# A change to a kernel

A Trainium2 kernel in Tile. Each change is traced through the code before it is run; then its result is given, and at the end why.

## The inputs

From the reference program:

~~~python
kernel_name = 'mk_sandwich_d1_jaxref_r4_adb6c4'
~~~

The reference program's inputs, by name, type and shape:

~~~text
L0_attn_hidden_states: float32 [4, 1024, 256]
L0_attn_attention_mask: float32 [4, 256]
L0_attn_rel_embeddings: float32 [128, 256]
L0_attn_Wq: float32 [256, 256]
L0_attn_bq: float32 [256]
L0_attn_Wk: float32 [256, 256]
L0_attn_bk: float32 [256]
L0_attn_Wv: float32 [256, 256]
L0_attn_bv: float32 [256]
L0_attn_Wo: float32 [256, 256]
L0_attn_bo: float32 [256]
L0_attn_ln_scale: float32 [256]
L0_attn_ln_bias: float32 [256]
L0_ffn_W1: float32 [8, 256, 1024]
L0_ffn_b1: float32 [8, 1024]
L0_ffn_W2: float32 [8, 1024, 256]
L0_ffn_b2: float32 [8, 256]
L0_ffn_Wr: float32 [256, 8]
L0_ffn_br: float32 [8]
~~~

## The kernel

This version passes the check below. Parts that the changes do not touch are left out, as marked.

~~~python
import math
from contextlib import ExitStack
import concourse.bass as bass
import concourse.tile as tile
from concourse import mybir
from concourse._compat import with_exitstack
F32 = mybir.dt.float32
AF = mybir.ActivationFunctionType
ALU = mybir.AluOpType
AX = mybir.AxisListType
PSUM = bass.MemoryType.PSUM
DRAM = bass.MemoryType.DRAM
P = 128
B, S, C = 4, 1024, 256
NH, D = 16, 16
HP = 32
NG = 4
GH = 4
NT = S // P
NTOK = B * S
SPAN = 64
E, FF = 8, 1024
NFC = FF // P
KC = C // P
W = 512
WIN = 3 * P
TW = 255
TC, TP = P, P
HI, LO = 55, 455
QB = 4
# ... lines 31 to 36 left out
SLOTS = E * NTOK + NTOK
I32 = mybir.dt.int32
SCALE = 1.0 / math.sqrt(D * 3)
# ... lines 40 to 47 left out
):
# ... lines 49 to 51 left out
    const = ctx.enter_context(tc.tile_pool(name="const", bufs=1))
    small = ctx.enter_context(tc.tile_pool(name="small", bufs=4))
    ident = const.tile([P, P], F32, name="ident")
# ... lines 55 to 57 left out
    hbm = ctx.enter_context(tc.tile_pool(name="hbm", bufs=1, space=DRAM))
    x1h = hbm.tile([NTOK + P, C], F32, name="x1h")
    x1a = hbm.tile([NTOK - S, C], F32, name="x1a")
    lists = hbm.tile([SLOTS, 1], I32, name="lists")
    b1h = hbm.tile([E, P, NFC], F32, name="b1h")
    dh = hbm.tile([E, C], F32, name="dh")
    rt = ctx.enter_context(tc.tile_pool(name="rt", bufs=1))
    def stats(agg, src):
        st = small.tile([P, 6], F32, name="st")
        nc.vector.bn_stats(out=st, in_=src)
        nc.vector.bn_aggr(out=agg, in_=st)
    def rsqrt(agg, n, eps):
        ve = small.tile([P, NT], F32, name="ve")
        rs = small.tile([P, NT], F32, name="rs")
        nc.vector.tensor_scalar(ve[:, :n], agg[:, :n, 1], eps, None, ALU.add)
        nc.gpsimd.tensor_tensor(rs[:, :n], ve[:, :n], half[:, :n], ALU.pow)
        return rs
    def normalize(dst, src, agg, rs, i):
        nc.vector.tensor_scalar(dst, src, agg[:, i, 0:1], rs[:, i : i + 1], ALU.subtract, ALU.mult)
    with ExitStack() as ax:
        wts = ax.enter_context(tc.tile_pool(name="wts", bufs=1))
        wq = wts.tile([P, KC, NG * P], F32, name="wq")
        wk = wts.tile([P, KC, NG * P], F32, name="wk")
        wv = wts.tile([P, KC, C], F32, name="wv")
        wo = wts.tile([P, KC, C], F32, name="wo")
        tab = wts.tile([P, NG, 2, TW + 1], F32, name="tab")
        bias = wts.tile([P, NG, 3], F32, name="bias")
        keep = wts.tile([P, 2], F32, name="keep")
        obb = wts.tile([P, 4, C], F32, name="obb")
        mask = wts.tile([P, 2, P], F32, name="mask")
        m4 = wts.tile([P, QB, P], F32, name="m4")
        p_u = ax.enter_context(tc.tile_pool(name="p_u", bufs=7, space=PSUM))
        p_v = ax.enter_context(tc.tile_pool(name="p_v", bufs=1, space=PSUM))
        xin = ax.enter_context(tc.tile_pool(name="xin", bufs=3))
# ... lines 92 to 104 stand in the diff
            agg = small.tile([P, NT, 2], F32, name="agg")
            for n in range(2):
                stats(agg[:, n, :], xt[:, n, :])
            begun[b, t] = xt, agg, rsqrt(agg, 2, 1e-5)
        def prep1(b, t):
            xt, agg, rs = begun[b, t]
            for n in range(2):
                normalize(xt[:, n, :], xt[:, n, :], agg, rs, n)
            begun[b, t] = xt
        def prep2(b, t):
            xt = begun.pop((b, t))
            if t == 0:
                xT[b] = xts.tile([P, KC, S], F32, name="xT")
            pm = unit()
            for n in range(2):
                for k in range(KC):
# ... lines 121 to 126 stand in the diff
            nc.sync.dma_start(out=xrh[r0 : r0 + 2 * P, :].rearrange("(t p) c -> p t c", p=P), in_=xt)
        wr = rt.tile([P, KC, E], F32, name="wr")
        brb = rt.tile([P, E], F32, name="brb")
        iota = rt.tile([P, E], F32, name="iota")
        ebase = rt.tile([P, E], F32, name="ebase")
        ones_m = rt.tile([P, P], F32, name="ones_m")
        before = rt.tile([P, P], F32, name="before")
        ids = rt.tile([P, B * NT], I32, name="ids")
        count = rt.tile([P, E], F32, name="count")
        rb = rt.tile([P, E * NFC], F32, name="rb")
        drow = rt.tile([E, C], F32, name="drow")
        dsum = rt.tile([P, C], F32, name="dsum")
        four = rt.tile([P, E], F32, name="four")
        num_e = rt.tile([P, E], F32, name="num_e")
# ... lines 141 to 161 stand in the diff
            nc.gpsimd.memset(dsum, 0.0)
            for e in range(E):
                nc.vector.tensor_reduce(four[:, e : e + 1], ident[:, e::HP], AX.X, ALU.add)
            nc.vector.tensor_scalar(num_e, iota, float(E), None, ALU.add)
# ... lines 166 to 257 stand in the diff
                        pm, lhsT=posk[:, g * P : (g + 1) * P], rhs=hot[:, n, :], start=True, stop=True
# ... lines 259 to 329 stand in the diff
            gs, ts = slice(g * P, (g + 1) * P), slice(t, t + 512)
            if (n, what) not in proj:
                for m in ("q",) if what == "q" else ("k", "k_hi"):
                    proj[n, m] = qkp.tile([P, S - 2 * P if m == "k_hi" else S], F32, name=m)
            w = wq if what == "q" else wk
            pm = unit()
            for kc in range(KC):
                nc.tensor.matmul(pm, lhsT=w[:, kc, gs], rhs=xT[b][:, kc, ts], start=(kc == 0), stop=(kc == KC - 1))
            if what == "q":
                nc.scalar.activation(proj[n, "q"][:, ts], pm, AF.Identity, bias=bias[:, g, 0:1], scale=SCALE)
            else:
                tl = min(t + 512, S - 2 * P)
                nc.scalar.activation(
                    proj[n, "k_hi"][:, t:tl], pm[:, : tl - t], AF.Identity, bias=bias[:, g, 1:2], scale=keep[:, 0:1]
                )
                nc.scalar.activation(proj[n, "k"][:, ts], pm, AF.Identity, bias=bias[:, g, 2:3], scale=keep[:, 1:2])
        vals = {}
        def values(b, t):
            if t == 0:
                vals[b] = []
                for g in range(NG):
                    v = vp.tile([P, NT, GH, VW], F32, name="v")
                    nc.gpsimd.memset(v[:, :, :, D:], 0.0)
                    nc.gpsimd.memset(v[:, :, :, D : D + 1], 1.0)
                    vals[b].append(v)
            pm = unit()
            for j in range(2):
                for kc in range(KC):
                    nc.tensor.matmul(
                        pm[:, j * C : (j + 1) * C], lhsT=xT[b][:, kc, (t + j) * P : (t + j + 1) * P],
                        rhs=wv[:, kc, :], start=(kc == 0), stop=(kc == KC - 1),
                    )
            for j in range(2):
                for g in range(NG):
                    nc.vector.tensor_tensor(
                        vals[b][g][:, t + j, :, :D],
                        pm[:, j * C + g * GH * D : j * C + (g + 1) * GH * D].rearrange("p (h e) -> p h e", e=D),
# ... lines 367 to 373 stand in the diff
            us = [unit() for _ in range(GH)]
            for m, src in enumerate(("q", "k")):
                for h in range(GH):
                    r = h * HP
                    nc.tensor.matmul(
# ... lines 379 to 397 stand in the diff
                    w = near[u, m][:, h, (0, 2 * P)[m] : (P, 3 * P)[m]]
                    nc.vector.scalar_tensor_tensor(w, mask[:, m, :], ends[u][:, m, h : h + 1], w, ALU.mult, ALU.add)
        kept, most = {}, {}
        def runs(i):
            x0 = max(i - 1, 0)
            z = min(i + 2, NT)
            xs = [(x0, z, False)]
            if x0 + 4 > NT:
                xs.insert(0, (NT - 4, x0, True))
            else:
                xs.insert(0, (z, x0 + 4, False))
            lo, hi = min(x0, NT - 4), x0 + 4
            ys = []
            if lo > 0:
                ys.append((0, lo, True))
            if hi < NT:
                ys.append((hi, NT, False))
            return xs, ys
        banks = {}
        def turn_x(u):
            n, i = divmod(u, NT)
            a, z = max(i - 1, 0), min(i + 2, NT)
            us = banks["x", u] = [unit() for _ in range(GH)]
            for h in range(GH):
                for c in range(a, z):
                    at = (i - c + 1) * P
                    nc.tensor.matmul(
                        us[h][:, (c - a) * P : (c - a + 1) * P], lhsT=near[u - i + c, 1][:, h, at : at + P], rhs=ident,
                        start=(c == a), stop=False, is_transpose=True,
                    )
        def first_x(u):
# ... lines 429 to 431 left out
            xs, _ = runs(i)
            us = banks.pop(("x", u))
            for c0, c1, small_k in xs:
                for h in range(GH):
                    r = h * HP
                    at = 0 if c0 == a else nw
# ... lines 438 to 445 left out
        def near_x(u, h0, h1):
            n, i = divmod(u, NT)
            a, z = max(i - 1, 0), min(i + 2, NT)
            nw, w0 = (z - a) * P, (a - i + 1) * P
            us, sn, mx = banks["n", u], kept[u], most[u]
            for h in range(h0, h1):
                nc.vector.tensor_tensor_reduce(
                    out=sn[:, h, w0 : w0 + nw], in0=us[h][:, :nw], in1=near[u, 0][:, h, w0 : w0 + nw],
                    scale=1.0, scalar=-3.0e38, op0=ALU.add, op1=ALU.max, accum_out=mx[:, h, 0:1],
                )
                nc.vector.tensor_reduce(mx[:, h, 1:2], us[h][:, nw:], AX.X, ALU.max)
        def first_y(u):
# ... lines 458 to 460 left out
            _, ys = runs(i)
            us = [unit() for _ in range(GH)]
            at = 0
# ... lines 464 to 488 left out
        def turn_near(blk, c):
            n, qb = divmod(blk, NQ)
            t0 = qb * QB
            us = banks["s", blk, c] = [unit() for _ in range(GH)]
            a, z = max(c - 1, t0), min(c + 2, t0 + QB)
            for h in range(GH):
                for t in range(a, z):
                    at = (c - t + 1) * P
                    nc.tensor.matmul(
                        us[h][:, (t - t0) * P : (t - t0 + 1) * P], lhsT=kept[n * NT + t][:, h, at : at + P], rhs=ident,
                        start=(t == a), stop=False, is_transpose=True,
                    )
        def second(blk, c):
# ... lines 502 to 521 left out
            pt = ptp.tile([P, GH, 512], F32, name="pt")
# ... lines 523 to 526 left out
        def attend(blk, c, pt, first, last):
# ... lines 528 to 535 left out
            sv = two.tile([P, 512], F32, name="sv")
            nc.scalar.copy(sv, pv)
            tails.append((blk, sv))
        tails = []
        def divide(blk, sv):
# ... lines 541 to 543 left out
                ctxs[b] = ctp.tile([P, NT, C], F32, name="ctx")
# ... lines 545 to 557 left out
        def others(e):
            w2 = []
            for n in range(2):
                w2.append(ctp.tile([P, NFC // 2, C], F32, name="w2", tag="o", bufs=2))
                nc.sync.dma_start(
                    out=w2[n], in_=w2_d[e, n * FF // 2 : (n + 1) * FF // 2].rearrange("(f p) c -> p f c", p=P)
                )
            lift = small.tile([P, NFC, HP], F32, name="lift", bufs=2)
            nc.vector.memset(lift, 0.0)
            nc.vector.tensor_copy(lift[:, :, :E], rb[:, e * NFC : (e + 1) * NFC].unsqueeze(2).to_broadcast([P, NFC, E]))
            nc.vector.memset(lift[:, :, e : e + 1], 0.0)
            begun[e] = w2, lift
        def others2(e):
            w2, lift = begun.pop(e)
            pm = unit()
            for f in range(NFC):
                r = f % 4 * HP
                nc.tensor.matmul(
                    pm[r : r + HP, :C], lhsT=lift[:, f, :], rhs=w2[f // 4][:, f % 4, :], start=(f < 4), stop=(f >= 4)
                )
            nc.vector.tensor_tensor(dsum, dsum, pm[:, :C], ALU.add)
            if e == E - 1:
                pm = unit()
                nc.tensor.matmul(pm[:E, :C], lhsT=four, rhs=dsum, start=True, stop=True)
                nc.vector.tensor_tensor(drow, drow, pm[:E, :C], ALU.add)
                nc.sync.dma_start(out=dh, in_=drow)
        queue, late, fetched = [], [], {}
        def fetch(b, hf, what, places=None):
            for t in range(0, NT // 2, 2):
                if (b, hf, t, what) not in fetched:
                    w = fetched[b, hf, t, what] = places.pop(0) if places else xin.tile([P, 2, C], F32, name="xt")
# ... lines 589 to 689 left out
            def place():
                pm = unit()
                pk = pm[:, : HT * E]
                nc.tensor.matmul(pk, lhsT=before, rhs=lg.rearrange("p n e -> p (n e)"), start=True, stop=False)
                nc.tensor.matmul(pk, lhsT=ones_m, rhs=acc.rearrange("p n e -> p (n e)"), start=False, stop=True)
                nc.vector.tensor_tensor(
                    acc, pk.rearrange("p (n e) -> p n e", e=E), ebase.unsqueeze(1).to_broadcast([P, HT, E]), ALU.add
                )
                nc.vector.tensor_tensor(acc, acc, lg, ALU.mult)
                sl = small.tile([P, HT], F32, name="sl")
                nc.vector.tensor_reduce(sl, acc, AX.X, ALU.add)
                si = small.tile([P, HT], I32, name="si")
                nc.vector.tensor_copy(si, sl)
                keep_["si"] = si
# ... lines 704 to 749 left out
        def spread(part):
# ... lines 751 to 763 left out
            base = blk_p.tile([P, E], F32, name="base")
# ... lines 765 to 771 left out
        def slots(part):
            cum, base = sized[part]
            n = NBS[part]
            hot = blk_p.tile([P, n, E + 1], F32, name="hot", bufs=1)
# ... lines 776 to 778 left out
            one = blk_p.tile([P, n, E], F32, name="one", bufs=1)
            nc.vector.tensor_tensor(one, hot[:, :, :E], hot[:, :, 1:], ALU.subtract)
            at = hot[:, :, :E]
# ... lines 782 to 795 left out
        def begin(i):
            part, j = (0, i) if i < NF else (1, i - NF)
            both, res = found[part]
            at = nc.sync.value_load(res[0:1, 0, j : j + 1], min_val=0, max_val=E * NTOK)
# ... lines 800 to 802 left out
        def weights(i):
# ... lines 804 to 810 left out
            if i % 4 == 0:
                tiles = (
                    stg.tile([P, GH, 2, TW + 1], F32, name="stage").rearrange("p h m w -> p (h m w)"),
# ... lines 814 to 816 left out
                tiles = [ptp.tile([P, GH, 512], F32, name="pt").rearrange("p h q -> p (h q)") for _ in range(2)]
# ... lines 818 to 884 left out
        def close(i):
# ... lines 886 to 888 left out
            nc.vector.tensor_tensor(y, y, v["x"], ALU.add)
            nc.gpsimd.indirect_dma_start(
                out=out_r, out_offset=bass.IndirectOffsetOnAxis(ap=v["it"][:, 0:1], axis=0),
                in_=y, in_offset=None, bounds_check=NTOK - 1, oob_is_err=False,
            )
        NU = B * NG * NT
        ORDER = {0: list(range(NT)), 1: [(3 + c) % NT for c in range(NT)]}
        pend = []
        def where(blk, m):
            return blk, ORDER[blk % NQ][m]
        def keys(blk, m):
            c = ORDER[blk % NQ][m]
            pend.append((blk, c, second(blk, c), m == 0, m == NT - 1))
        def sums(keep):
            if len(pend) > keep:
                attend(*pend.pop(0))
        def extras(u):
            n, i = divmod(u, NT)
# ... lines 907 to 925 stand in the diff
        def ahead(u, f, lag):
            n, i = divmod(u, NT)
# ... lines 928 to 945 stand in the diff
                f(*args)
        def one_late():
            if late:
                f, *args = late.pop(0)
                f(*args)
        started = []
        def start(i):
            for j in range(len(started), min(i + 1, NB)):
                if j >= NF:
                    if queue or late:
                        break
                    begin(j)
                gather(j)
                started.append(j)
        def fetch_last():
            places = []
            for _ in range(2):
                w = ring.tile([P, GH, WIN], F32, name="qpos", bufs=2).rearrange("p h w -> p (h w)")
# ... lines 964 to 966 left out
        EARLY = {
            (NU - 3, 1): [(weights, 0)],
            (NU - 2, 2): [(start, 2)],
            (NU - 1, 2): [(measure, 0), (measure, 1), (center, 0)],
            (NU, 0): [(weights, 1)],
            (NU, 1): [(turn_in, 0)],
            (NU, 2): [(center, 1), (layer1, 0)],
            (NU + 1, 0): [(fetch_last,)],
            (NU + 1, 1): [(turn_in, 1), (measure, 2), (start, 4)],
            (NU + 1, 2): [(layer2, 0)],
            (NU + 2, 1): [(center, 2)],
            (NU + 2, 2): [(layer1, 1), (close, 0)],
            (NU + 3, 0): [(weights, 2)],
            (NU + 3, 1): [(turn_in, 2), (measure, 3), (start, 5)],
            (NU + 3, 2): [(layer2, 1)],
        }
        def early(u, place):
            for f, *args in EARLY.get((u, place), []):
                f(*args)
        for u in range(NU + QB):
# ... lines 987 to 1004 stand in the diff
                    near_x(u, 2, GH)
# ... lines 1006 to 1047 stand in the diff
                if one:
# ... lines 1049 to 1084 stand in the diff
            sums(0)
        divide(*tails.pop(0))
        weights(3)
        weights(4)
        for i in range(2, NB):
            if i + 1 < NB:
                center(i + 1)
            layer1(i)
            close(i - 1)
            slot()
            if i + 3 < NB:
                while len(started) <= i + 3:
                    slot()
                    if not queue:
                        one_late()
# ... lines 1100 to 1124 left out
def _constants():
# ... lines 1126 to 1132 left out
    gmask = np.zeros((P, NG), np.float32)
# ... lines 1134 to 1143 left out
def kernel(**inputs):
# ... lines 1145 to 1151 left out
    for name, a in given.items():
        arrays[f"in_{name}_dram"] = a
        args.append(nc.dram_tensor(f"in_{name}_dram", a.shape, mybir.dt.from_np(a.dtype), kind="ExternalInput").ap())
# ... lines 1155 to 1159 left out
~~~

## The check

Each version is built for the chip and then run in the instruction-level simulator with its race detector on. The run must end, and the outputs must be finite and agree with the reference within bounds. A version can fail by a data race, a semaphore race, a deadlock, NaN or inf, wrong values, a read of memory that it has not written, or a refusal by the build. The simulator fills memory that was never written with NaN and refuses most reads of bytes that still belong to an earlier tile. Tile gives a tile its slot at its first write; tiles of one tag take their slots in the order in which the code first writes them, while other ready work may be reordered; a deadlock over slots is found when the kernel is built.

## Change 1, to the kernel above

~~~diff
--- before.py
+++ after.py
@@ -92,13 +92,15 @@
         xts = ax.enter_context(tc.tile_pool(name="xts", bufs=1))
         dram = ax.enter_context(tc.tile_pool(name="dram", bufs=1, space=DRAM))
         xrh = dram.tile([NTOK, C], F32, name="xrh")
-        shifts = [[dram.tile([P, GH, W], F32, name=f"shift{n}{m}") for m in range(2)] for n in range(3)]
+        shifts = [dram.tile([P + 1, GH, 2, W], F32, name=f"shift{n}") for n in range(3)]
         def unit():
             return p_u.tile([P, 512], F32, name="u")
         xT = {}
         begun = {}
-        def load(b, t, pool=xin):
-            xt = begun[b, t] = pool.tile([P, 2, C], F32, name="xt")
+        def load(b, t, xt=None):
+            if xt is None:
+                xt = xin.tile([P, 2, C], F32, name="xt")
+            begun[b, t] = xt
             nc.sync.dma_start(out=xt, in_=x_t[b][:, t : t + 2, :])
         def prep(b, t):
             xt = begun[b, t]
@@ -121,6 +123,11 @@
                     at = (k * 2 + n) * P
                     nc.tensor.transpose(pm[:, at : at + P], xt[:, n, k * P : (k + 1) * P], ident)
             nc.scalar.copy(xT[b][:, :, t * P : (t + 2) * P], pm.rearrange("p (k t) -> p k t", k=KC))
+            begun[b, t] = xt
+            if b:
+                prep3(b, t)
+        def prep3(b, t):
+            xt = begun.pop((b, t))
             for n in range(2):
                 nc.gpsimd.tensor_tensor(xt[:, n, :], xt[:, n, :], obb[:, 0, :], ALU.add)
             r0 = (b * NT + t) * P
@@ -141,21 +148,28 @@
         steps = rt.tile([P, B * NT], F32, name="steps")
         behind_t = rt.tile([P, B * NT], F32, name="behind_t")
         ahead_t = rt.tile([P, B * NT], F32, name="ahead_t")
-        def route_setup(sp):
+        ax.enter_context(tc.manual_schedule())
+        ctp = ax.enter_context(tc.tile_pool(name="ctp", bufs=1))
+        two = ax.enter_context(tc.tile_pool(name="two", bufs=3))
+        hot = ctp.tile([P, 2, W], F32, name="hot", tag="o", bufs=2)
+        mix = ctp.tile([P, 2, NG, P], F32, name="mix", tag="o", bufs=2)
+        wT = ctp.tile([P, NG, 2, KC, P], F32, name="wT", tag="ctx")
+        posk = two.tile([P, NG * P], F32, name="posk", tag="sv")
+        relT = rt.tile([P, KC, P], F32, name="relT")
+        bk_row = two.tile([1, NH, HP], F32, name="bk_row", tag="sv")
+        x6 = two.tile([P, 2, C], F32, name="x6", tag="sv")
+        row = rt.tile([P, 5], F32, name="row")
+        far = rt.tile([P, 2, NG, 3], F32, name="far")
+        gmask = rt.tile([P, NG], F32, name="gmask")
+        rows = rt.tile([P, 3], F32, name="rows")
+        def load_routes():
             nc.sync.dma_start(out=wr, in_=wr_d.rearrange("(k p) e -> p k e", p=P))
             nc.sync.dma_start(out=brb, in_=br_d.partition_broadcast(P))
             nc.sync.dma_start(out=iota, in_=iota_d)
+        def route_setup():
             nc.vector.tensor_scalar(ebase, iota, float(E), float(NTOK), ALU.add, ALU.mult)
             nc.gpsimd.affine_select(
                 out=before, in_=ones_m, pattern=[[1, P]], compare_op=ALU.is_gt, fill=0.0, base=0, channel_multiplier=-1
-            )
-            nc.gpsimd.affine_select(
-                out=mask[:, 0, :], in_=ones_m, pattern=[[-1, P]], compare_op=ALU.is_ge, fill=0.0,
-                base=TC - P, channel_multiplier=1,
-            )
-            nc.gpsimd.affine_select(
-                out=mask[:, 1, :], in_=ones_m, pattern=[[1, P]], compare_op=ALU.is_ge, fill=0.0,
-                base=3 * P - 1 - TP - TW, channel_multiplier=-1,
             )
             nc.gpsimd.iota(ids, pattern=[[P, B * NT]], base=0, channel_multiplier=1)
             nc.gpsimd.memset(count, 0.0)
@@ -166,92 +180,83 @@
             nc.gpsimd.iota(steps, pattern=[[1, B * NT]], base=0, channel_multiplier=0, allow_small_or_imprecise_dtypes=True)
             nc.vector.tensor_scalar(behind_t, steps, float(TB), None, ALU.mult)
             nc.vector.tensor_scalar(ahead_t, behind_t, float(TB), None, ALU.add)
-            pad = sp.tile([P, SLOTS // P], I32, name="pad")
+            pad = blk_p.tile([P, SLOTS // P], I32, name="pad", bufs=1)
             nc.gpsimd.memset(pad, NTOK)
             nc.sync.dma_start(out=lists.rearrange("(p n) o -> p (n o)", p=P), in_=pad)
-        def clear(sp):
-            zero = sp.tile([P, GH, W - TW - P], F32, name="zero")
-            nc.gpsimd.memset(zero, 0.0)
-            for pair in shifts:
-                for dt, c0 in zip(pair, (TC, TP)):
-                    nc.sync.dma_start(out=dt[:, :, :c0], in_=zero[:, :, :c0])
-                    nc.sync.dma_start(out=dt[:, :, c0 + TW :], in_=zero[:, :, : W - TW - c0])
-            nc.sync.dma_start(out=x1h[NTOK:, :], in_=zero[:, :2, :P])
+        def others_tiles(sp):
+            return sp[: E * NFC, :P], sp[:E, P : P + C], sp[:, P + C : P + C + E * NFC]
+        def others_load(sp):
+            b1r, b2r, _ = others_tiles(sp)
+            nc.sync.dma_start(out=b1r, in_=b1_d.rearrange("e (f p) -> (e f) p", p=P))
+            nc.sync.dma_start(out=b2r, in_=b2_d)
         def others_setup(sp):
-            b1r = sp.tile([E * NFC, P], F32, name="b1r")
-            nc.sync.dma_start(out=b1r, in_=b1_d.rearrange("e (f p) -> (e f) p", p=P))
-            b2r = sp.tile([E, C], F32, name="b2r")
-            nc.sync.dma_start(out=b2r, in_=b2_d)
+            b1r, b2r, b1c = others_tiles(sp)
             pm = unit()
             nc.tensor.transpose(pm[:, : E * NFC], b1r, ident[: E * NFC, : E * NFC])
-            b1c = sp.tile([P, E * NFC], F32, name="b1c")
             nc.vector.tensor_copy(b1c, pm[:, : E * NFC])
-            nc.sync.dma_start(out=b1h.rearrange("e p f -> p e f"), in_=b1c.rearrange("p (e f) -> p e f", e=E))
             nc.vector.tensor_scalar(rb, b1c, 0.0, None, ALU.max)
             pm = unit()
             nc.tensor.matmul(pm[:E, :C], lhsT=ones_m[:E, :E], rhs=b2r, start=True, stop=True)
             nc.vector.tensor_copy(drow, pm[:E, :C])
+        def others_store(sp):
+            b1c = others_tiles(sp)[2]
+            nc.sync.dma_start(out=b1h.rearrange("e p f -> p e f"), in_=b1c.rearrange("p (e f) -> p e f", e=E))
         with tc.tile_pool(name="setup", bufs=1) as sp:
             relr = sp.tile([P, C], F32, name="relr")
+            raw = sp.tile([P, 2, KC, C], F32, name="raw")
+            brow = sp.tile([1, 2, C], F32, name="brow")
+            zero = sp.tile([P, W - TW], F32, name="zero")
+            bq_row = sp.tile([1, NH, HP], F32, name="bq_row")
+            bcol = rt.tile([P, 2, NG], F32, name="bcol")
             nc.sync.dma_start(out=relr, in_=rel_d)
-            raw = sp.tile([P, 2, KC, C], F32, name="raw")
             nc.sync.dma_start(out=raw[:, 1], in_=wk_d.rearrange("(k p) c -> p k c", p=P))
-            brow = sp.tile([1, 2, C], F32, name="brow")
-            for n, d in enumerate((bq_d, bk_d)):
+            for n, d in ((1, bk_d), (0, bq_d)):
                 nc.sync.dma_start(out=brow[:, n, :], in_=d.rearrange("(o c) -> o c", o=1))
-            hot = sp.tile([P, 2, W], F32, name="hot")
+            load(0, 0)
             nc.sync.dma_start(out=hot[:, 0, :], in_=hotc_d)
             nc.sync.dma_start(out=hot[:, 1, :], in_=hotp_d)
-            gmask = sp.tile([P, NG], F32, name="gmask")
             nc.sync.dma_start(out=gmask, in_=gmask_d)
             nc.sync.dma_start(out=raw[:, 0], in_=wq_d.rearrange("(k p) c -> p k c", p=P))
-            for t in range(0, NT, 2):
-                load(0, t, sp if t == 6 else xin)
-            for n, d in enumerate((bo_d, lns_d, lnb_d, bv_d)):
-                nc.sync.dma_start(out=obb[:, n, :], in_=d.partition_broadcast(P))
+            load(0, 2)
+            def clear(n):
+                nc.sync.dma_start(
+                    out=shifts[n][:P, :, :, : W - TW].rearrange("p h m w -> p (h m) w"),
+                    in_=zero.unsqueeze(1).to_broadcast([P, 2 * GH, W - TW]),
+                )
+                nc.sync.dma_start(out=shifts[n][P : P + 1, 0, 0, :1], in_=zero[:1, :1])
             nc.gpsimd.memset(ones_m, 1.0)
-            for w in (wk, wq):
-                nc.gpsimd.memset(w, 0.0)
-            nc.gpsimd.memset(m4, 0.0)
-            for n, w in ((1, wk), (0, wq)):
-                nc.vector.tensor_copy(
-                    w.rearrange("p k (h e) -> p k h e", e=HP)[:, :, :, :D],
-                    raw[:, n].rearrange("p k (h e) -> p k h e", e=D),
-                )
-            ones = ones_m[0:1, :]
-            bpad = sp.tile([1, 2, NH, HP], F32, name="bpad")
-            nc.vector.memset(bpad, 0.0)
-            for n in range(2):
-                nc.vector.tensor_copy(bpad[:, n, :, :D], brow[:, n, :].rearrange("p (h e) -> p h e", e=D))
-            bflat = bpad.rearrange("o n h e -> o n (h e)")
-            bcol = sp.tile([P, 2, NG], F32, name="bcol")
-            pm = unit()
-            for n in range(2):
-                for g in range(NG):
-                    nc.tensor.matmul(
-                        pm[:, n * NG + g : n * NG + g + 1], lhsT=bflat[:, n, g * P : (g + 1) * P],
-                        rhs=ones[:, 0:1], start=True, stop=True,
-                    )
-            nc.vector.tensor_copy(bcol.rearrange("p n g -> p (n g)"), pm[:, : 2 * NG])
-            row = sp.tile([P, 5], F32, name="row")
+            nc.gpsimd.memset(wk, 0.0)
+            nc.gpsimd.memset(zero, 0.0)
+            nc.gpsimd.memset(wq, 0.0)
+            for w in (bk_row, bq_row):
+                nc.vector.memset(w, 0.0)
             for j in range(5):
                 nc.vector.tensor_reduce(row[:, j : j + 1], ident[:, D + j :: HP], AX.X, ALU.add)
             nc.vector.tensor_scalar(keep[:, 0:1], row[:, 3:4], -1.0, 1.0, ALU.mult, ALU.add)
             nc.vector.tensor_scalar(keep[:, 1:2], row[:, 2:3], -1.0, 1.0, ALU.mult, ALU.add)
-            relT = sp.tile([P, KC, P], F32, name="relT")
-            pm = unit()
-            for k in range(KC):
-                nc.tensor.transpose(pm[:, k * P : (k + 1) * P], relr[:, k * P : (k + 1) * P], ident)
-            nc.vector.tensor_copy(relT.rearrange("p k t -> p (k t)"), pm[:, :C])
-            posk = sp.tile([P, NG * P], F32, name="posk")
-            pm = unit()
-            for k in range(KC):
-                nc.tensor.matmul(pm, lhsT=relT[:, k, :], rhs=wk[:, k, :], start=(k == 0), stop=False)
-            nc.tensor.matmul(pm, lhsT=ones, rhs=bflat[:, 1, :], start=False, stop=True)
-            nc.vector.tensor_copy(posk, pm)
-            far = sp.tile([P, 2, NG, 2], F32, name="far")
-            mix = sp.tile([P, 2, NG, P], F32, name="mix")
-            for g in range(NG):
+            nc.vector.tensor_tensor(rows[:, 0:1], row[:, 2:3], row[:, 3:4], ALU.add)
+            for j in range(2):
+                nc.vector.tensor_tensor(rows[:, 1 + j : 2 + j], row[:, j : j + 1], row[:, 4:5], ALU.add)
+            for n in range(2):
+                nc.vector.tensor_copy(mix[:, n], ident.unsqueeze(1).to_broadcast([P, NG, P]))
+            def widen(n, w):
+                nc.vector.tensor_copy(
+                    w.rearrange("p k (h e) -> p k h e", e=HP)[:, :, :, :D],
+                    raw[:, n].rearrange("p k (h e) -> p k h e", e=D),
+                )
+            def turn_w(g, n, w):
+                pm = unit()
+                for k in range(KC):
+                    nc.tensor.transpose(pm[:, k * P : (k + 1) * P], w[:, k, g * P : (g + 1) * P], ident)
+                nc.scalar.copy(wT[:, g, n].rearrange("p k c -> p (k c)"), pm[:, :C])
+            def key_pos(g0, g1):
+                pm = unit()
+                n = (g1 - g0) * P
+                for k in range(KC):
+                    nc.tensor.matmul(pm[:, :n], lhsT=relT[:, k, :], rhs=wk[:, k, g0 * P : g1 * P], start=(k == 0), stop=False)
+                nc.tensor.matmul(pm[:, :n], lhsT=ones, rhs=bflat[1][:, g0 * P : g1 * P], start=False, stop=True)
+                nc.scalar.copy(posk[:, g0 * P : g1 * P], pm[:, :n])
+            def columns(g):
                 for n, (c0, hi, lo, sc) in enumerate(((TC, HI, LO, 1.0), (TP, LO, HI, SCALE))):
                     pm = unit()
                     nc.tensor.matmul(
@@ -259,71 +264,80 @@
                     )
                     nc.vector.tensor_scalar(far[:, n, g, 0:1], pm[:, hi : hi + 1], sc, None, ALU.mult)
                     nc.vector.tensor_scalar(far[:, n, g, 1:2], pm[:, lo : lo + 1], sc, None, ALU.mult)
-                    nc.vector.tensor_scalar(
-                        tab[:, g, n, :TW], pm[:, c0 : c0 + TW], sc, far[:, n, g, 1:2], ALU.mult, ALU.subtract
-                    )
-                    nc.vector.tensor_tensor(tab[:, g, n, TW:], far[:, n, g, 0:1], far[:, n, g, 1:2], ALU.subtract)
-                    nc.vector.tensor_copy(mix[:, n, g, :], ident)
                     for j in range(2):
                         nc.vector.tensor_scalar(
                             mix[:, n, g, D + 2 * n + j :: HP], gmask, far[:, n, g, j : j + 1], None, ALU.mult
                         )
-            for t in range(0, NT, 2):
-                prep(0, t)
-                prep1(0, t)
-                prep2(0, t)
-            turned = {}
-            for n, w in enumerate((wq, wk)):
-                for g in range(NG):
-                    pm = unit()
+                    nc.vector.tensor_scalar(far[:, n, g, 2:3], pm[:, lo : lo + 1], -sc, None, ALU.mult)
+                    nc.scalar.activation(tab[:, g, n, :TW], pm[:, c0 : c0 + TW], AF.Identity, bias=far[:, n, g, 2:3], scale=sc)
+                    nc.vector.tensor_tensor(tab[:, g, n, TW:], far[:, n, g, 0:1], far[:, n, g, 1:2], ALU.subtract)
+            def bias_rows():
+                pm = unit()
+                for n in range(2):
+                    for g in range(NG):
+                        nc.tensor.matmul(
+                            pm[:, n * NG + g : n * NG + g + 1], lhsT=bflat[n][:, g * P : (g + 1) * P],
+                            rhs=ones[:, 0:1], start=True, stop=True,
+                        )
+                nc.vector.tensor_copy(bcol.rearrange("p n g -> p (n g)"), pm[:, : 2 * NG])
+            def fold(g):
+                pm = unit()
+                for n in range(2):
                     for k in range(KC):
-                        nc.tensor.transpose(pm[:, k * P : (k + 1) * P], w[:, k, g * P : (g + 1) * P], ident)
-                    wT = turned[n, g] = sp.tile([P, KC, P], F32, name="wT", bufs=2 * NG)
-                    nc.scalar.copy(wT.rearrange("p k c -> p (k c)"), pm[:, :C])
-            for n, w in enumerate((wq, wk)):
-                for g in range(NG):
-                    pm = unit()
-                    for k in range(KC):
-                        nc.tensor.matmul(
-                            pm[:, k * P : (k + 1) * P], lhsT=turned[n, g][:, k, :], rhs=mix[:, n, g, :], start=True, stop=True
-                        )
+                        at = (n * KC + k) * P
+                        nc.tensor.matmul(pm[:, at : at + P], lhsT=wT[:, g, n, k, :], rhs=mix[:, n, g, :], start=True, stop=True)
+                for n, w in enumerate((wq, wk)):
                     at = D + 2 * n
                     nc.vector.tensor_copy(
                         w[:, :, g * P : (g + 1) * P].rearrange("p k (h e) -> p k h e", e=HP)[:, :, :, at : at + 2],
-                        pm[:, :C].rearrange("p (k h e) -> p k h e", k=KC, e=HP)[:, :, :, at : at + 2],
+                        pm[:, n * C : (n + 1) * C].rearrange("p (k h e) -> p k h e", k=KC, e=HP)[:, :, :, at : at + 2],
                     )
-            pm = unit()
-            for n in range(2):
-                for g in range(NG):
-                    nc.tensor.matmul(
-                        pm[:, n * NG + g : n * NG + g + 1], lhsT=mix[:, n, g, :], rhs=bcol[:, n, g : g + 1],
-                        start=True, stop=True,
-                    )
-            for g in range(NG):
-                nc.vector.tensor_scalar(bias[:, g, 0:1], pm[:, g : g + 1], SCALE, row[:, 2:3], ALU.mult, ALU.add)
-                nc.vector.tensor_tensor(bias[:, g, 0:1], bias[:, g, 0:1], row[:, 3:4], ALU.add)
+                pm = unit()
+                for n in range(2):
+                    nc.tensor.matmul(pm[:, n : n + 1], lhsT=mix[:, n, g, :], rhs=bcol[:, n, g : g + 1], start=True, stop=True)
+                nc.vector.tensor_scalar(bias[:, g, 0:1], pm[:, 0:1], SCALE, rows[:, 0:1], ALU.mult, ALU.add)
                 for j in range(2):
                     nc.vector.tensor_scalar(
-                        bias[:, g, 1 + j : 2 + j], pm[:, NG + g : NG + g + 1], keep[:, j : j + 1], row[:, j : j + 1],
-                        ALU.mult, ALU.add,
+                        bias[:, g, 1 + j : 2 + j], pm[:, 1:2], keep[:, j : j + 1], rows[:, 1 + j : 2 + j], ALU.mult, ALU.add
                     )
-                    nc.vector.tensor_tensor(bias[:, g, 1 + j : 2 + j], bias[:, g, 1 + j : 2 + j], row[:, 4:5], ALU.add)
-            nc.sync.dma_start(out=wv, in_=wv_d.rearrange("(k p) c -> p k c", p=P))
-            route_setup(sp)
-            nc.sync.dma_start(out=wo, in_=wo_d.rearrange("(k p) c -> p k c", p=P))
-            others_setup(sp)
-            clear(sp)
-        ax.enter_context(tc.manual_schedule())
-        ctp = ax.enter_context(tc.tile_pool(name="ctp", bufs=1))
-        two = ax.enter_context(tc.tile_pool(name="two", bufs=3))
+            ones = ones_m[0:1, :]
+            bflat = [w.rearrange("o h e -> o (h e)") for w in (bq_row, bk_row)]
+            pm = unit()
+            for k in range(KC):
+                nc.tensor.transpose(pm[:, k * P : (k + 1) * P], relr[:, k * P : (k + 1) * P], ident)
+            nc.scalar.copy(relT.rearrange("p k t -> p (k t)"), pm[:, :C])
+            widen(1, wk)
+            for n, w in ((1, bk_row), (0, bq_row)):
+                nc.vector.tensor_copy(w[:, :, :D], brow[:, n, :].rearrange("p (h e) -> p h e", e=D))
+            turn_w(0, 1, wk)
+            key_pos(0, 1)
+            prep(0, 0)
+            bias_rows()
+            columns(0)
+            prep1(0, 0)
+            widen(0, wq)
+            prep(0, 2)
+            turn_w(0, 0, wq)
+            prep2(0, 0)
+            prep1(0, 2)
+            prep2(0, 2)
+            fold(0)
+            for n in range(3):
+                clear(n)
+                if n == 0:
+                    load(0, 4)
+                    load(0, 6, x6)
+                    nc.sync.dma_start(out=wv, in_=wv_d.rearrange("(k p) c -> p k c", p=P))
+                    for n_, d in ((3, bv_d), (0, bo_d)):
+                        nc.sync.dma_start(out=obb[:, n_, :], in_=d.partition_broadcast(P))
+            nc.sync.dma_start(out=x1h[NTOK:, :], in_=zero[:, :C])
         stg = ax.enter_context(tc.tile_pool(name="stg", bufs=1))
+        ptp = ax.enter_context(tc.tile_pool(name="ptp", bufs=2))
         blk_p = ax.enter_context(tc.tile_pool(name="blk", bufs=4))
         qkp = ax.enter_context(tc.tile_pool(name="qkp", bufs=2))
         vp = ax.enter_context(tc.tile_pool(name="vp", bufs=NG + 1))
         ring = ax.enter_context(tc.tile_pool(name="ring", bufs=4))
-        ptp = ax.enter_context(tc.tile_pool(name="ptp", bufs=2))
         pv = p_v.tile([P, 512], F32, name="pv")
-        nc.vector.memset(pv, 0.0)
         proj = {}
         def project(n, what, t):
             b, g = divmod(n, NG)
@@ -367,7 +381,7 @@
                         obb[:, 3, g * GH * D : (g + 1) * GH * D].rearrange("p (h e) -> p h e", e=D), ALU.add,
                     )
         near, ends = {}, {}
-        def tables(u):
+        def tables(u, place=None):
             n, i = divmod(u, NT)
             g = n % NG
             ts = slice(i * P, (i + 1) * P)
@@ -379,19 +393,26 @@
                         us[h][:, m * (TW + 1) : (m + 1) * (TW + 1)], lhsT=proj[n, src][r : r + HP, ts],
                         rhs=tab[r : r + HP, g, m, :], start=True, stop=True,
                     )
-            st = stg.tile([P, GH, 2, TW + 1], F32, name="stage")
+            if place is None:
+                place = stg.tile([P, GH, 2, TW + 1], F32, name="stage").rearrange("p h m w -> p (h m w)")
+            st = place.rearrange("p (h m w) -> p h m w", h=GH, m=2)
             for h in range(GH):
                 nc.scalar.copy(st[:, h].rearrange("p m w -> p (m w)"), us[h][:, : 2 * (TW + 1)])
-            en = small.tile([P, 2, GH], F32, name="ends")
+            en = small.tile([P, 2, GH], F32, name="ends", bufs=6)
             nc.gpsimd.tensor_copy(en, st[:, :, :, TW].rearrange("p h m -> p m h"))
             ends[u] = en
-            for m, c0 in ((1, TP), (0, TC)):
-                nc.sync.dma_start(out=shifts[u % 3][m][:, :, c0 : c0 + TW], in_=st[:, :, m, :TW])
+            for m0, m1 in ((1, 2), (0, 1)) if u < QB else ((0, 2),):
+                nc.sync.dma_start(out=shifts[u % 3][:P, :, m0:m1, W - TW :], in_=st[:, :, m0:m1, :TW])
         def skewed(u, m):
-            dt = shifts[u % 3][m]
+            dt = shifts[u % 3]
+            i = u % NT
+            c0, c1 = (P if i == 0 else 0), (2 * P if i == NT - 1 else WIN)
             near[u, m] = nr = ring.tile([P, GH, WIN], F32, name=("qpos", "kpos")[m], bufs=(2, 4)[m])
-            skew = bass.AP(tensor=dt.tensor, offset=dt.offset + P - 1, ap=[[GH * W - 1, P], [W, GH], [1, WIN]])
-            nc.sync.dma_start(out=nr, in_=skew)
+            skew = bass.AP(
+                tensor=dt.tensor, offset=dt.offset + m * W + W - TW - 1 + c0,
+                ap=[[2 * GH * W - 1, P], [2 * W, GH], [1, c1 - c0]],
+            )
+            nc.sync.dma_start(out=nr[:, :, c0:c1], in_=skew)
         def mend(u, m):
             if u % NT != (0, NT - 1)[m]:
                 for h in range(GH):
@@ -907,19 +928,20 @@
             b, g = divmod(n, NG)
             if u >= NU:
                 return
-            if u % 3 == 1 and u // 3 < E:
-                others(u // 3)
-            if u % 3 == 0 and 1 <= u // 3 <= E:
-                others2(u // 3 - 1)
+            setup_rest(u)
+            if u % 3 == 0 and 2 <= u // 3 < E + 2:
+                others(u // 3 - 2)
+            if u % 3 == 2 and 2 <= u // 3 < E + 2:
+                others2(u // 3 - 2)
             if g == 0 and i < 4 and b:
                 values(b, 2 * i)
             if n + 1 < NU // NT:
-                if i == 4:
+                if i == 3:
                     project(n + 1, "q", 0)
                     project(n + 1, "k", 0)
+                elif i == 4:
+                    project(n + 1, "k", 512)
                 elif i == 5:
-                    project(n + 1, "k", 512)
-                elif i == 6:
                     project(n + 1, "q", 512)
                 if g == NG - 1 and b + 1 < B and 1 <= i < 5:
                     prep2(b + 1, 2 * i - 2)
@@ -928,18 +950,70 @@
             b, g = divmod(n, NG)
             if u < NU and g == NG - 1 and b + 1 < B and 0 <= i - lag < 4:
                 f(b + 1, 2 * (i - lag))
-        for what in ("q", "k"):
-            for t in (0, 512):
-                project(0, what, t)
-        for u in range(3):
-            tables(u)
-            skewed(u, 1)
+        def mask_setup():
+            nc.gpsimd.affine_select(
+                out=mask[:, 0, :], in_=ones_m, pattern=[[-1, P]], compare_op=ALU.is_ge, fill=0.0,
+                base=TC - P, channel_multiplier=1,
+            )
+            nc.gpsimd.affine_select(
+                out=mask[:, 1, :], in_=ones_m, pattern=[[1, P]], compare_op=ALU.is_ge, fill=0.0,
+                base=3 * P - 1 - TP - TW, channel_multiplier=-1,
+            )
+            nc.gpsimd.memset(m4, 0.0)
+            nc.vector.memset(pv, 0.0)
+        def place():
+            return ptp.tile([P, GH, 512], F32, name="pt").rearrange("p h w -> p (h w)")
+        prep(0, 4)
+        prep(0, 6)
+        project(0, "q", 0)
+        project(0, "k", 0)
+        prep1(0, 4)
+        prep1(0, 6)
+        tables(0)
+        mask_setup()
+        prep2(0, 4)
+        prep2(0, 6)
+        tables(1, place())
+        skewed(0, 1)
+        project(0, "k", 512)
+        tables(2, place())
+        skewed(1, 1)
+        skewed(0, 0)
+        aside = place().rearrange("p (n h q) -> n p h q", n=4, h=GH)
+        project(0, "q", 512)
+        values(0, 0)
+        values(0, 2)
+        skewed(2, 1)
+        tables(3)
+        skewed(1, 0)
+        for t in range(0, NT, 2):
+            prep3(0, t)
+        key_pos(1, NG)
+        mend(0, 1)
+        mend(1, 1)
+        mend(0, 0)
+        misc = []
+        def setup_rest(u):
+            g = u + 1
+            if g < NG:
+                for n, w in ((1, wk), (0, wq)):
+                    turn_w(g, n, w)
+                columns(g)
             if u < 2:
-                skewed(u, 0)
-            values(0, 2 * u)
-        values(0, 6)
-        for u, m in ((0, 1), (1, 1), (0, 0)):
-            mend(u, m)
+                values(0, 4 + 2 * u)
+            elif u == 3:
+                load_routes()
+            elif u == 4:
+                misc.append(ctp.tile([P, 4, C], F32, name="misc", tag="o", bufs=2).rearrange("p n c -> p (n c)"))
+                others_load(misc[0])
+                nc.sync.dma_start(out=wo, in_=wo_d.rearrange("(k p) c -> p k c", p=P))
+                for j, d in ((1, lns_d), (2, lnb_d)):
+                    nc.sync.dma_start(out=obb[:, j, :], in_=d.partition_broadcast(P))
+            elif u == 5:
+                others_setup(misc[0])
+                others_store(misc[0])
+            elif u == 7:
+                route_setup()
         def slot():
             if queue and not (late and queue[0][0] is begin):
                 f, *args = queue.pop(0)
@@ -987,18 +1061,34 @@
             blk, s = u // QB - 1, u % QB
             one = u < NU
             two_ = blk >= 0
-            if s == 0:
-                early(u, 0)
-                slot()
-                ahead(u, load, 0)
+            if u < QB:
+                turn_x(u)
+                first_x(u)
+                near_x(u, 0, GH)
+                if u + 4 < NU:
+                    tables(u + 4)
+                if u + 3 < NU:
+                    skewed(u + 3, 1)
+                if u + 2 < NU:
+                    skewed(u + 2, 0)
+                if u:
+                    fold(u)
+                if u + 2 < NU:
+                    mend(u + 2, 1)
+                first_y(u)
+                if u + 1 < NU:
+                    mend(u + 1, 0)
+                extras(u)
+            elif s == 0:
                 if one:
                     turn_x(u)
                 if one:
                     first_x(u)
+                if one:
+                    near_x(u, 0, 2)
                 if two_:
                     pm = maxima(blk)
-                if one:
-                    near_x(u, 0, 2)
+                one_late()
                 if two_:
                     add_maxima(blk, pm)
                 if one:
@@ -1006,42 +1096,45 @@
                 sums(0)
                 if two_:
                     turn_near(*where(blk, 2 * s))
-                if tails:
-                    divide(*tails.pop(0))
-                if two_:
-                    keys(blk, 2 * s)
-                if u + 2 < NU:
-                    mend(u + 2, 1)
-                ahead(u, prep, 0)
-                slot()
-                if u + 3 < NU:
-                    tables(u + 3)
-                    skewed(u + 3, 1)
-                if 0 < u + 2 < NU:
-                    skewed(u + 2, 0)
-                sums(0)
-                slot()
-                early(u, 1)
-                if two_:
-                    turn_near(*where(blk, 2 * s + 1))
-                if two_:
-                    keys(blk, 2 * s + 1)
                 if not one:
                     slot()
                     slot()
+                if two_:
+                    keys(blk, 2 * s)
+                if tails:
+                    divide(*tails.pop(0))
+                slot()
+                ahead(u, prep1, 1)
+                ahead(u, load, 0)
+                extras(u)
+                if u + 2 < NU:
+                    mend(u + 2, 1)
+                slot()
+                if u + 4 < NU:
+                    tables(u + 4)
+                if u + 3 < NU:
+                    skewed(u + 3, 1)
+                if u + 2 < NU:
+                    skewed(u + 2, 0)
+                slot()
+                early(u, 1)
                 if u + 1 < NU:
                     mend(u + 1, 0)
-                ahead(u, prep1, 1)
+                early(u, 0)
+                if two_:
+                    turn_near(*where(blk, 2 * s + 1))
+                ahead(u, prep, 0)
+                if two_:
+                    keys(blk, 2 * s + 1)
+                sums(0)
                 if one:
                     first_y(u)
-                one_late()
                 early(u, 2)
-                extras(u)
             else:
-                early(u, 0)
-                ahead(u, load, 0)
                 if two_:
                     turn_near(*where(blk, 2 * s))
+                if tails:
+                    divide(*tails.pop(0))
                 if two_:
                     keys(blk, 2 * s)
                 slot()
@@ -1049,36 +1142,37 @@
                     turn_x(u)
                 if one:
                     first_x(u)
-                if one:
-                    near_x(u, 0, GH)
-                slot()
-                if u + 2 < NU:
-                    mend(u + 2, 1)
-                sums(0)
-                if u + 3 < NU:
-                    tables(u + 3)
-                    skewed(u + 3, 1)
-                if 0 < u + 2 < NU:
-                    skewed(u + 2, 0)
-                if u + 1 < NU:
-                    mend(u + 1, 0)
-                if tails:
-                    divide(*tails.pop(0))
-                sums(0)
+                ahead(u, load, 0)
                 early(u, 1)
-                if two_:
-                    turn_near(*where(blk, 2 * s + 1))
-                ahead(u, prep1, 1)
-                if two_:
-                    keys(blk, 2 * s + 1)
-                if one:
-                    first_y(u)
-                slot()
                 if not one:
                     slot()
                     slot()
+                if one:
+                    near_x(u, 0, GH)
+                ahead(u, prep1, 1)
+                slot()
+                sums(0)
+                if u + 4 < NU:
+                    tables(u + 4)
+                if u + 3 < NU:
+                    skewed(u + 3, 1)
+                if u + 2 < NU:
+                    skewed(u + 2, 0)
+                one_late()
+                sums(0)
+                if two_:
+                    turn_near(*where(blk, 2 * s + 1))
+                early(u, 0)
+                if two_:
+                    keys(blk, 2 * s + 1)
+                if u + 2 < NU:
+                    mend(u + 2, 1)
+                if one:
+                    first_y(u)
                 ahead(u, prep, 0)
-                one_late()
+                slot()
+                if u + 1 < NU:
+                    mend(u + 1, 0)
                 early(u, 2)
                 extras(u)
         while pend:
~~~

### Trace

1. Hunks in order.
- `shifts` becomes three DRAM tiles `[P+1, GH, 2, W]`; `load` accepts a tile.
- `prep2` splits off `prep3` (`obb[:,0]`, `xrh`).
- `manual_schedule`, `ctp`, `two` move ahead of setup. New tiles: `hot`, `mix` (tag `o`, 2 slots), `wT` (tag `ctx`, 1), `posk`, `bk_row`, `x6` (tag `sv`, 3), and `relT`, `row`, `far`, `gmask`, `rows` in `rt`.
- `route_setup` and `others_setup` are split; `pad` moves to `blk_p`.
- Setup becomes per-group functions; `clear` is rewritten; `zero` is `[P, W-TW]`.
- `ptp` is reordered; the `pv` memset moves to `mask_setup`.
- `tables` gets `place`, `ends` gets `bufs=6`, tables land at column `W-TW`; `skewed` gets new strides.
- `extras` is retimed; new prologue, `setup_rest`, unused view `aside`.
- Main loop: a `u < QB` branch, `tables(u + 4)`.

2. Does the skew read only written bytes? `W-TW` = 257, a partition row is 4096 elements, the step is 4095. For p, h, m, j the address is 4096p + 1024h + 512m + (256 + j − p).
- The old read was column 127 + j − p with the table at 128; the new one is 256 + j − p with the table at 257. Both give table index j − p − 1.
- The column runs from 256 − 127 = 129 to 256 + 383 = 639. Columns 129..256 are zeroed by `clear`, 257..511 come from `tables`, and 512..639 fall into columns 0..127 of the next (h, m) block, also zeroed.
- For h=3, m=1 the overflow enters row p+1. At p=126 the top column is 513, in row 127. At p=127 it is 512, element `[P,0,0,0]`, written by `out=shifts[n][P : P + 1, 0, 0, :1]`. Every address has a writer.

3. Partial windows. For i=0 `nr[:, :, 0:128]` stays unwritten, for i=7 `256:384`.
- `near_x`, i=0: a=0, `w0` = 128, `nw` = 256, columns 128..383. For i=7: a=6, `w0` = 0, columns 0..255.
- `turn_x` reads tile c at `at = (i-c+1)*P`. Tile 0 is read by i=0,1 at 128 and 256; tile 7 by i=6,7 at 0 and 128.
- `mend` m=0 touches 0:128 and skips i=0; m=1 touches 256:384 and skips i=7. The holes are never read.

4. Does `tables(u + 4)` overwrite a shift slot still needed? Slot (u+4)%3 held u+1. `skewed(u+1, 0)` was written in trip u−1 and `skewed(u+1, 1)` in u−2. In the prologue `tables(3)` takes slot 0 after `skewed(0, 1)` and `skewed(0, 0)`; trip 0's `tables(4)` takes slot 1 after `skewed(1, 1)` and `skewed(1, 0)`. These are accesses to one pool tile, so Tile orders them; the hand-built AP over `dt.tensor` spans a range overlapping both the zero and table writes.

5. Producer before consumer.
- `tables(8)` runs in trip 4 and needs `proj[1]` columns 0:128: projected at i=3. `fold(1)` runs in trip 1, after `turn_w(1, ..)` and `columns(1)` in `extras(0)` and `key_pos(1, NG)` in the prologue.
- `tables(12)` (trip 8) needs 512 onward: i=4 and i=5. `fold(2)`, `fold(3)` in trips 2, 3 precede projections at u=11, 19.
- Next batch: `prep2(b+1, 0..6)` at i=1..4. At i=3 `project(n+1, .., 0)` stands before `prep2(b+1, 4)` and reads columns 0:512, written at i=1, 2. At i=4 `project(n + 1, "k", 512)` reads `xT[b+1][:, kc, 512:1024]`.

6. That i=4 read, with u=28 (n=3, g=3, b=0). The `extras` body runs `project(4, "k", 512)` first, then `if g == NG - 1 and b + 1 < B and 1 <= i < 5: prep2(b + 1, 2 * i - 2)`, which is `prep2(1, 6)`.
- `prep2(1, 6)` writes `xT[1][:, :, 768:1024]`. Earlier trips wrote t=0 (u=25, columns 0:256), t=2 (u=26, 256:512), t=4 (u=27, 512:768).
- `xT[1]` is a new tile made at `t == 0`: `xT[b] = xts.tile([P, KC, S], ...)`. With `bufs=1` it takes the slot of `xT[0]`.
- The matmul `rhs=xT[b][:, kc, ts]` with `ts` = 512:1024 is traced before the `nc.scalar.copy` into 768:1024. The copy therefore follows the read as a write-after-read, and columns 768:1023 still hold `xT[0]`'s bytes.
- The old code projected `"k", 512` at i=5, one trip after `prep2(b+1, 6)`. Only `load`, `prep` and `prep1` go through `ahead`, so no other line writes those columns sooner.
- This is a read of an earlier tile's bytes, fixed by program order, and it repeats at u=60 and u=92.

7. Could a slot deadlock at build come first?
- `sv` (3 slots): `bk_row` is last read in `key_pos(1, NG)`, `x6` in `prep3(0, 6)`, `posk` in `columns(3)` at u=2. The first `sv` in `attend` comes after u=4.
- `o` (2 slots): `hot` ends at `columns(3)` (u=2), `mix` at `fold(3)` (u=3); `misc` is written at u=4 and last read at u=5; `others(0)` takes both at u=6, `others2(0)` frees them at u=8, `others(1)` follows at u=9.
- `ctx`: `wT` ends at `fold(3)`, before any `divide`.
- `pt` (2 slots): both `place()` tiles are read within their `tables` call. `aside` is never written, so it takes no slot; its split 4·4·128 = 2048 fits.
- `xt` (3 slots): three tiles plus `x6`, all released by `prep3` in the prologue.
- `kpos` (4): at `skewed(u+3, 1)` tiles u−1..u+2 would be live, but u−1's last reader `turn_x(u)` is earlier in every branch. `qpos` (2): `near_x(u)` precedes `skewed(u+2, 0)`.
- `xT[1]` needs `xT[0]` free at u=25; its last reader is `project(3, "q", 512)` at u=21.
- `q`, `k` (2): `proj[n+1]` at i=3 needs `proj[n-1]` released; its last `keys` belong to block 2n−1, run in trips 8n..8n+3. At u=8n+3 `extras` is the last call, after both `keys`. No cycle shows.

8. Remaining places.
- `zero[:, :C]` is 256 of 257 columns, matching `x1h[NTOK:]`.
- `dsum` is zeroed in `route_setup` at u=7, before `others2(0)` at u=8; `rb` is written at u=5, read at u=6. `obb[:,0]` and `obb[:,3]` load in setup before `prep3` and `values`.
- `values(0, 4)`, `values(0, 6)` run at u=0, 1, ahead of the first `attend`.
- `bias_rows` opens several one-column groups in a bank with `start=True, stop=True`; the Trainium skill's page "PSUM — Partial Sum Buffer" states such a matmul clears bits, not data, so the columns survive.
- `ctp` and `two` now coexist with `setup`, but the larger pools open after it closes. The main-phase growth is small (`relT` 1 KiB, `pad` 288·4 = 1152 bytes); the total cannot be formed from the printed lines.
- Bodies of `first_x`, `second`, `attend` and `divide` are left out.

9. Weighing. Skew addressing, slot tags and most orderings close on printed lines; the SBUF total stays open as a possible build refusal. The certain fault is step 6: at u=28 the key projection reads `xT[1]` columns 768:1024 before `prep2(1, 6)` writes them, on every schedule. The simulator is expected to refuse that read, since the bytes still belong to `xT[0]`.

Verdict before the run: it reads memory that it has not written, or goes out of bounds (chance of passing: 4 in 100).

### Result

The version read memory that it had not written, or went out of bounds.

~~~text
RuntimeError: Attempt to read data for sbuf tensor xT_4166 (id: 350) accessed memory that's potentially conflicting with
  - xT_253 (line 119, id: 63)
~~~

## Trying a fix

Step 6 found this fault: `xT_4166` is `xT[1]`, whose columns 768:1023 `project(4, "k", 512)` reads at u=28, and `xT_253`, line 119, is the earlier `xT[0]` in the one slot. The repair has to put `prep2(1, 6)` before that read.

~~~diff
--- before.py
+++ after.py
@@ -937,4 +937,6 @@
                 values(b, 2 * i)
             if n + 1 < NU // NT:
+                if g == NG - 1 and b + 1 < B and 1 <= i < 5:
+                    prep2(b + 1, 2 * i - 2)
                 if i == 3:
                     project(n + 1, "q", 0)
@@ -944,6 +946,4 @@
                 elif i == 5:
                     project(n + 1, "q", 512)
-                if g == NG - 1 and b + 1 < B and 1 <= i < 5:
-                    prep2(b + 1, 2 * i - 2)
         def ahead(u, f, lag):
             n, i = divmod(u, NT)
~~~

At i=4 the copy into columns 768:1024 now precedes the key projection, also at u=60 and u=92. `prep1(b + 1, 6)` already stands before `extras(u)` in that trip. No tile or space is added; only the order of two PSUM users changes, with no bank held across them. The build had already succeeded. The remaining risk is a fault later in the run, in the retimed tail whose bodies are left out. Chance of passing: 88 in 100.

The patched version passed the check.

The patched version passed, so placing `prep2` before the projections in `extras` cures the fault; it was not run on a chip. Every projection keeps the trip that the change gave it. What it gives up is the call order of `prep2` and the projections at i=3 and i=4; at i=3 that order was not at fault. Moving `project(n + 1, "k", 512)` one trip later would also place the read after its writer.

## Why change 1 failed

The rule comes from the code and the message: each column of a new tile must be written under that tile before it is read, and the simulator refuses most reads of bytes that still belong to the slot's earlier owner. Before the change, `project(n + 1, "k", 512)` stood at i=5, one trip after the last `prep2`, and that distance made the order of calls inside `extras` harmless.

A chip would be harmed (not run): `proj[4, "k"]` columns 768:1024 would come from batch 0's tokens, and likewise, one batch on each time, at u=60 and u=92.

The trace in hindsight. Step 6 decided it: it set the order of calls inside `extras` at u=28 against the columns that each `prep2` had written.

The failing run got past the build, which settles the SBUF total left open in steps 8 and 9 and the slot cycles of step 7. Step 3's "The holes are never read" and step 7's release of `proj[n-1]` rested partly on left-out bodies such as `first_x` and `second`. Step 4 took it that Tile orders the hand-built AP over `dt.tensor`. The patched version keeps those lines and passed, which supports all three in the simulator alone.

To carry over. When a change moves a reader to an earlier trip of an unrolled schedule, list the columns of its source tile written up to that call, and check the order of calls within the trip in which the last piece is written. Do this wherever a new tile begins, as here at the batch boundary, where a `bufs=1` tile takes over the slot of the one before.
